# A change to a kernel

A Trainium2 kernel in raw Bass. Each change is traced through the code before it is run; then its result is given, and at the end why.

## The inputs

The reference program's inputs, by name, type and shape:

~~~text
x: float32 [16, 512, 128]
adj: int32 [16, 512, 512]
L0_gnn_W: float32 [128, 128]
L0_gnn_a: float32 [1, 256]
L1_gnn_W: float32 [128, 128]
L1_gnn_a: float32 [256, 1]
L2_gnn_W_w: float32 [128, 128]
L2_gnn_W_b: float32 [128]
L2_gnn_ai_w: float32 [1, 128]
L2_gnn_ai_b: float32 [1]
L2_gnn_aj_w: float32 [1, 128]
L2_gnn_aj_b: float32 [1]
L3_gnn_adj: float32 [1]
L3_gnn_weight: float32 [4, 128, 128]
L3_gnn_bias: float32 [128]
~~~

## The kernel

This version passes the check below. Parts that the changes do not touch are left out, as marked.

~~~python
from contextlib import ExitStack
import concourse.bass as bass
from concourse import mybir
F32 = mybir.dt.float32
BF16 = mybir.dt.bfloat16
I32 = mybir.dt.int32
ALU = mybir.AluOpType
ACT = mybir.ActivationFunctionType
AX = mybir.AxisListType
P = 128
G = 16
N = 512
D = 128
C = N // P
REL = 4
EPS = 1e-5
SLOPE = 0.2
R_MAX = 5.5e34
TINY = 1e-37
LAYERS = 3
S1, S2, DEG = 129, 130, 131
FIRST, ALL_STEPS = -4, 2 + G * (LAYERS + 1)
LAST_ATTENTION, ATTENTION_END = G * LAYERS - 4, G * LAYERS + 2
R_EIGHTY, EXPONENT, BIAS, Z, RZ = range(5)
class Item:
    def __init__(self, l, g, r):
        self.l, self.g, self.r, self.b = l, g, r % 4, r % 2
        self.done = g + (G * l + 1)
        self.of_layer = g + 1
def item(n):
    return Item(n // G, n % G, n % G) if n >= 0 else None
def build(nc, x, adj, adj_rows, w_in, w_out, a_in, b2, ab2, w3, b3, out):
    ctx = ExitStack()
    with ctx:
        def sb(name, shape, dt=F32):
            return ctx.enter_context(nc.sbuf_tensor(name, shape, dt))
        def pb(name, shape, dt=F32):
            return ctx.enter_context(nc.psum_tensor(name, shape, dt))
        sems = {}
        def sem(name):
            if name not in sems:
                sems[name] = ctx.enter_context(nc.semaphore(name))
            return sems[name]
        X = sb("X", [P, G, C, D])
        MT = sb("MT", [P, G, C, N], BF16)
# ... lines 46 to 52 left out
        x_sum = sb("x_sum", [P, 2])
        hx = sb("hx", [P, 4, C, 132])
        h_mean = sb("h_mean", [P, 2, D])
        h_scaled = sb("h_scaled", [P, 2, C, D])
        smax_own = sb("smax_own", [P, 2])
        smax = sb("smax", [P, 2])
        shifts = sb("shifts", [P, 2, 3])
        factors_raw = sb("factors_raw", [P, 2, 3, C])
        factors = sb("factors", [P, 2, 3, C])
        neg_d = sb("neg_d", [P, 2, C])
        q_rows = sb("q_rows", [P, 2, N])
        edge = sb("edge", [P, C, N])
        PT = sb("PT", [P, 2, C, N])
        col_tmp = sb("col_tmp", [P, 2, 5, C])
        col_full = sb("col_full", [P, G, C])
# ... lines 68 to 78 left out
        neg_mean = sb("neg_mean", [P, 2, C])
        offset = sb("offset", [P, 2, C])
        elu_low_arg = sb("elu_low_arg", [P, C, D])
        centered = sb("centered", [P, C, D])
# ... lines 83 to 105 left out
        b2_ab = sb("b2_ab", [P, 2])
        shift_add = sb("shift_add", [P, LAYERS, 3])
# ... lines 108 to 110 left out
        rows_ps = pb("rows_ps", [P, N])
        o_ps = [pb(f"o_ps{b}", [P, C, 256]) for b in range(2)]
# ... lines 113 to 115 left out
        def pipeline(slot, begin, end, items):
            for n in range(begin, end):
                slot(lambda k, n=n: item(n + k) if n + k < items else None, n)
        def last_layers(attention_slot, relation_slot):
            def slot(at, n):
                if n < ATTENTION_END:
                    attention_slot(lambda k: at(k) if at(k) and at(k).l < LAYERS else None, n)
                relation_slot(lambda k: at(k) if at(k) and at(k).l == LAYERS else None, n)
            return slot
        def halves(it):
            return it.of_layer + (G if it.l == 2 else 0)
        def landed(it):
            return 16 * (it.g // 4 + 1)
        def settle(eng):
            eng.wait_ge(sem("ready"), 1)
        def not_binary(eng):
            eng.wait_ge(sem("flag"), 1)
            return eng.value_load(flag_int[0:1, 0:1], min_val=0, max_val=1) > 0
        @block.sync
        def _(sp):
            def load(it):
                if it.g >= 2:
                    sp.wait_ge(sem("mask"), it.of_layer - 2)
                    sp.wait_ge(sem("flag_sum"), it.of_layer - 2)
                sp.dma_start(adj_in[:, it.b, :, :], adj[it.g, :, :, :]).then_inc(sem(f"adj_in{it.r}"), 16)
            def load_x(it):
                sp.dma_start(X[:, it.g, :, :], x[it.g, :, :, :]).then_inc(sem(f"x_in{it.r}"), 16)
# ... lines 143 to 164 left out
        W_IN = 16 * 6
        @block.gpsimd
        def _(pool):
# ... lines 168 to 175 left out
            def mean(it):
# ... lines 177 to 179 left out
                elif it.g >= 2:
                    pool.wait_ge(sem("residual"), it.done - 2)
                pool.wait_ge(sem("h_mean"), halves(it))
                if it.l == 0:
                    pool.wait_ge(sem("empty_row"), it.of_layer)
                pool.tensor_tensor(mean_term[:, it.b, :, :],
                                   h_mean[:, it.b, :].unsqueeze(1).broadcast_to([P, C, D]),
                                   empty_row[:, it.g, :].unsqueeze(2).broadcast_to([P, C, D]),
                                   ALU.mult).then_inc(sem("mean_raw"), 1)
                if it.l == 2:
                    pool.wait_ge(sem("mean_raw"), halves(it))
                    pool.tensor_tensor(mean_term[:, it.b, :, :], mean_term[:, it.b, :, :],
                                       bias2_less_one[:, :].unsqueeze(1).broadcast_to([P, C, D]),
                                       ALU.add).then_inc(sem("mean_term"), 1)
            def add_residual(it):
                if it.g >= 2:
                    pool.wait_ge(sem("y_sum"), it.done - 2)
                pool.wait_ge(sem(f"x_in{it.r}"), landed(it))
                pool.wait_ge(sem("mean_raw"), it.done)
                pool.tensor_tensor(residual[:, it.b, :, :], X[:, it.g, :, :], mean_term[:, it.b, :, :],
                                   ALU.add).then_inc(sem("residual"), 1)
            def scale_h(it):
                pool.wait_ge(sem("rz_col"), it.of_layer)
                pool.wait_ge(sem("att"), it.done - 2)
                pool.tensor_tensor(h_scaled[:, it.b, :, :], hx[:, it.r, :, 1:1 + D],
                                   col_tmp[:, it.b, RZ, :].unsqueeze(2).broadcast_to([P, C, D]),
                                   ALU.mult).then_inc(sem("h_scaled"), 1)
            def find_rstd(it):
                pool.wait_ge(sem("mean_var"), it.done)
                pool.tensor_tensor(var_eps[:, it.b, :], mean_var[:, it.b, :, 1], eps_tile[:], ALU.add)\
                    .then_inc(sem("var_eps"), 1)
                pool.wait_ge(sem("var_eps"), it.done)
                pool.tensor_tensor(rstd[:, it.b, :], var_eps[:, it.b, :], neg_half[:], ALU.pow)\
                    .then_inc(sem("rstd"), 1)
            def find_offset(it):
                pool.tensor_tensor(neg_mean[:, it.b, :], mean_var[:, it.b, :, 0], minus_one[:], ALU.mult)\
                    .then_inc(sem("neg_mean"), 1)
                pool.wait_ge(sem("rstd"), it.done)
                pool.wait_ge(sem("neg_mean"), it.of_layer)
                pool.tensor_tensor(offset[:, it.b, :], neg_mean[:, it.b, :], rstd[:, it.b, :], ALU.mult)\
                    .then_inc(sem("offset"), 1)
            def normalize(it):
                if it.l > 0 or it.g >= 1:
                    pool.wait_ge(sem("x_new"), it.done - 1)
                pool.tensor_tensor(centered[:, :, :], y[:, it.b, :, :],
                                   mean_var[:, it.b, :, 0].unsqueeze(2).broadcast_to([P, C, D]),
                                   ALU.subtract).then_inc(sem("centered"), 1)
                pool.wait_ge(sem("centered"), it.done)
                pool.wait_ge(sem("rstd"), it.done)
                pool.tensor_tensor(X[:, it.g, :, :], centered[:, :, :],
                                   rstd[:, it.b, :].unsqueeze(2).broadcast_to([P, C, D]),
                                   ALU.mult).then_inc(sem("x_new"), 1)
            def elu_low(it):
                pool.wait_ge(sem("elu_exp"), it.done - G)
                pool.tensor_tensor(elu_exp[:, :, :], elu_exp[:, :, :], X[:, it.g, :, :], ALU.add)\
                    .then_inc(sem("elu_low"), 1)
                if it.l == 1:
                    pool.wait_ge(sem("elu_high"), it.of_layer)
                    pool.wait_ge(sem("elu_low"), it.of_layer)
                    pool.tensor_tensor(y[:, it.b, :, :], elu_high[:, :, :], elu_exp[:, :, :], ALU.add)\
                        .then_inc(sem("y_sum"), 1)
            def attention_slot(at, n):
                if at(-1) and at(-1).l == 1:
                    elu_low(at(-1))
                if at(1) and at(1).l != 1:
                    mean(at(1))
                if at(-1) and at(-1).l == 2:
                    elu_low(at(-1))
                if at(-2) and at(-2).l == 2:
                    find_rstd(at(-2))
                if at(-2):
                    normalize(at(-2))
                if at(-1) and at(-1).l != 2:
                    find_rstd(at(-1))
                if at(1) and at(1).l == 0:
                    add_residual(at(1))
                if at(1) and at(1).l == 1:
                    scale_h(at(1))
            def relation_slot(at, n):
                if at(1):
                    it = at(1)
                    pool.wait_ge(sem("y_sum"), it.done - 2)
                    pool.tensor_tensor(residual[:, it.b, :, :], X[:, it.g, :, :],
                                       bias3[:, :].unsqueeze(1).broadcast_to([P, C, D]),
                                       ALU.add).then_inc(sem("residual"), 1)
                if at(-1):
                    find_rstd(at(-1))
                    find_offset(at(-1))
            pipeline(attention_slot, FIRST, LAST_ATTENTION, G * LAYERS)
            pool.wait_ge(sem("w_late"), 32)
            with pool.If(not_binary(pool)):
                pipeline(attention_slot, LAST_ATTENTION, ATTENTION_END, G * LAYERS)
                with pool.Fori(0, G) as g:
                    pool.wait_ge(sem("x_new"), g + (G * 2 + 1))
                    pool.wait_ge(sem("rel_x_new"), g + 1)
                    pool.tensor_copy(x_cur[:, :, :], X[:, g, :, :]).then_inc(sem("rel_x_cur"), 1)
                    pool.tensor_tensor(residual[:, 0, :, :], X[:, g, :, :],
                                       bias3[:, :].unsqueeze(1).broadcast_to([P, C, D]),
                                       ALU.add).then_inc(sem("rel_residual"), 1)
                    pool.wait_ge(sem("rel_mean_var"), g + 1)
                    pool.tensor_tensor(neg_mean[:, 0, :], mean_var[:, 0, :, 0], minus_one[:], ALU.mult)\
# ... lines 281 to 293 left out
        def _(pe):
# ... lines 295 to 302 left out
            def transpose_x(rows):
                for c in range(C):
                    last = pe.transpose(xT_ps[:, c * P:(c + 1) * P], rows[:, c, :], ident[:])
                return last
            def next_transpose(it):
                if it.l > 0 or it.g >= 1:
                    pe.wait_ge(sem("xT"), it.done - 1)
                if it.l == 0:
                    pe.wait_ge(sem(f"x_in{it.r}"), landed(it))
                else:
                    pe.wait_ge(sem("x_new"), it.done - G)
                transpose_x(X[:, it.g, :, :]).then_inc(sem("xT_ps"), 1)
            def project(it):
# ... lines 316 to 318 left out
                        pe.wait_ge(sem("hx"), it.done - 1)
# ... lines 320 to 323 left out
                    pe.wait_ge(sem("hx"), it.done - 1)
# ... lines 325 to 337 left out
                if it.l == 0:
                    for ic in range(C):
                        for jc in range(C):
                            last = pe.matmul(h_ps[:, ic, 130:131], MT[:, it.g, jc, ic * P:(ic + 1) * P],
                                             ones_bf[:, 0:1], start=(jc == 0), stop=(jc == C - 1))
                last.then_inc(sem("h_ps"), 1)
            def spread_max(it):
                pe.wait_ge(sem("smax_own"), it.done)
                pe.transpose(smax_ps, smax_own[:, it.b:it.b + 1].broadcast_to([P, P]), ident[:])\
                    .then_inc(sem("smax_ps"), 1)
            def spread_rows(it):
                if it.l == 1:
                    pe.wait_ge(sem("hx"), it.done)
                else:
                    pe.wait_ge(sem("factors"), halves(it))
                if it.l > 0 or it.g >= 1:
                    pe.wait_ge(sem("edge"), (it.done - 1) * C)
                for c in range(C):
                    col = hx[:, it.r, c, S1:S1 + 1] if it.l == 1 else factors[:, it.b, 0, c:c + 1]
                    last = pe.transpose(rows_ps[:, c * P:(c + 1) * P], col.broadcast_to([P, P]), ident[:])
                last.then_inc(sem("rows_ps"), 1)
            def attend(it):
                pe.wait_ge(sem("PT"), it.done * C)
                if it.l == 1:
                    pe.wait_ge(sem("h_scaled"), it.of_layer)
                for ic in range(C):
                    for jc in range(C):
                        lhsT = PT[:, it.b, jc, ic * P:(ic + 1) * P]
                        if it.l == 1:
                            last = pe.matmul(o_ps[it.b][:, ic, 1:1 + D], lhsT, h_scaled[:, it.b, jc, :],
                                             start=(jc == 0), stop=(jc == C - 1))
                        else:
                            last = pe.matmul(o_ps[it.b][:, ic, 0:1 + D], lhsT, hx[:, it.r, jc, 0:1 + D],
                                             start=(jc == 0), stop=(jc == C - 1))
                last.then_inc(sem("att"), 1)
            def attention_slot(at, n):
                if at(1):
                    spread_rows(at(1))
                if at(2):
                    spread_max(at(2))
                if n == G - 2:
                    pe.wait_ge(sem("flag_own"), 1)
                    pe.wait_ge(sem("xT"), at(3).done)
                    pe.transpose(xT_ps[:, 0:P], flag_own[:, 0:1].broadcast_to([P, P]), ident[:])\
                        .then_inc(sem("flag_ps"), 1)
                    pe.wait_ge(sem("flag_max"), 1)
                if at(4):
                    next_transpose(at(4))
                if at(3):
                    project(at(3))
                if at(0):
                    attend(at(0))
            def relate(o, g, r, first, final):
                for ic in range(C):
                    for jc in range(C):
                        for part in range(3):
                            last = pe.matmul(o[:, ic, 1:1 + D], MT[:, g, jc, ic * P:(ic + 1) * P],
                                             split[:, r, part, jc, :], start=(first and jc == 0 and part == 0),
                                             stop=(final and jc == C - 1 and part == 2),
                                             skip_group_check=not (first and final))
                return last
            def relation_slot(at, n):
                if at(4):
                    next_transpose(at(4))
                if at(3):
                    project(at(3))
                if at(0):
                    it = at(0)
                    pe.wait_ge(sem("split"), it.of_layer)
                    if it.g < 2:
                        pe.wait_ge(sem("y_lin"), G - 1 + it.g)
                    else:
                        pe.wait_ge(sem("y_sum"), it.done - 2)
                    relate(o_ps[it.b], it.g, it.r, True, True).then_inc(sem("att"), 1)
# ... lines 412 to 432 left out
        def _(act):
# ... lines 434 to 444 left out
            def take_xT(it):
                act.wait_ge(sem("xT_ps"), it.done)
                if it.l > 0 or it.g >= 2:
                    act.wait_ge(sem("h_ps"), it.done - 2)
                extra = dict(accum_out=x_sum[:, it.b:it.b + 1]) if it.l in (0, 2) else {}
                act.activation(xT[:, it.b, :], xT_ps[:], ACT.Copy, **extra).then_inc(sem("xT"), 1)
            def take_h(it):
                act.wait_ge(sem("h_ps"), it.done)
                if it.l == LAYERS:
                    act.copy(split[:, it.r, 0, :, :], h_ps[:, :, 0:D]).then_inc(sem("split_hi"), 1)
                    return
                if it.l in (0, 2):
                    if it.l > 0 or it.g >= 2:
                        act.wait_ge(sem("mean_raw"), halves(it) - 2)
                    act.activation(h_mean[:, it.b, :].rearrange("p (e d) -> p e d", e=2), h_mean_ps, ACT.Copy,
                                   scale=1.0 / N).then_inc(sem("h_mean"), 1)
                width = 131 if it.l == 0 else 130
                act.copy(hx[:, it.r, :, 1:1 + width], h_ps[:, :, 0:width]).then_inc(sem("hx"), 1)
            def node_factors(it):
                act.wait_ge(sem("shifts"), halves(it))
                for f, (s, scale) in enumerate(((S1, 1 - SLOPE), (S2, 1.0), (S2, SLOPE))):
                    last = act.activation(factors_raw[:, it.b, f, :], hx[:, it.r, :, s], ACT.Exp,
                                          scale=scale, bias=shifts[:, it.b, f:f + 1])
                last.then_inc(sem("factors_raw"), 1)
            def take_rows(it):
                act.wait_ge(sem("rows_ps"), it.done)
                if it.g >= 1:
                    act.wait_ge(sem("edge_lin"), (it.of_layer - 1) * C)
                act.copy(q_rows[:, 0, :], rows_ps[:])
                act.activation(q_rows[:, 1, :], rows_ps[:], ACT.Copy, scale=SLOPE).then_inc(sem("rows_taken"), 1)
            def edges(it, cs):
                if cs[0] == 0:
                    if it.l == 1:
                        act.wait_ge(sem("col_bias"), it.of_layer)
                    else:
                        act.wait_ge(sem("rows_ps"), it.done)
                        act.wait_ge(sem("neg_d"), halves(it))
                for c in cs:
                    if it.l == 1:
                        act.wait_ge(sem("edge_lin"), (it.of_layer - 1) * C + (c + 1))
                        act.activation(edge[:, c, :], edge[:, c, :], ACT.Exp, bias=col_tmp[:, it.b, BIAS, c:c + 1],
                                       scale=col_full[:, it.g, c:c + 1]).then_inc(sem("edge"), 1)
                    else:
                        if it.l > 0 or it.g >= 1:
                            act.wait_ge(sem("PT"), (it.done - 2) * C + (c + 1))
                        act.activation(edge[:, c, :], rows_ps[:], ACT.Relu, bias=neg_d[:, it.b, c:c + 1],
                                       scale=factors[:, it.b, 1, c:c + 1]).then_inc(sem("edge"), 1)
            def elu(it):
                if it.l > 1 or it.g >= 1:
                    act.wait_ge(sem("elu_exp"), it.done - (G + 1))
                if it.l == 1:
                    act.wait_ge(sem("att"), it.done)
                    lin_ps = o_ps[it.b][:, :, 1:1 + D]
                    act.activation(elu_low_arg[:, :, :], lin_ps, ACT.Relu, scale=-1.0)\
                        .then_inc(sem("elu_low_arg"), 1)
                    act.wait_ge(sem("y_sum"), it.done - 1)
                    act.activation(elu_high[:, :, :], lin_ps, ACT.Relu).then_inc(sem("elu_high_raw"), 1)
                else:
                    act.wait_ge(sem("y_lin"), it.of_layer)
                    act.activation(elu_low_arg[:, :, :], lin[:, it.b, :, :], ACT.Relu, scale=-1.0,
                                   bias=minus_one[:, 0:1]).then_inc(sem("elu_low_arg"), 1)
                    act.wait_ge(sem("y_sum"), it.done - 1)
                act.wait_ge(sem("elu_low_arg"), it.done - G)
                act.activation(elu_exp[:, :, :], elu_low_arg[:, :, :], ACT.Exp, scale=-1.0)\
                    .then_inc(sem("elu_exp"), 1)
                if it.l == 1:
                    act.wait_ge(sem("elu_high_raw"), it.of_layer)
                    act.activation(elu_high[:, :, :], elu_high[:, :, :], ACT.Identity, bias=minus_one[:, 0:1])\
                        .then_inc(sem("elu_high"), 1)
            def normalize(b, g, offset_sem, done, name):
                act.wait_ge(offset_sem, done)
                for c in range(C):
                    last = act.activation(X[:, g, c, :], y[:, b, c, :], ACT.Identity, bias=offset[:, b, c:c + 1],
                                          scale=rstd[:, b, c:c + 1])
                last.then_inc(sem(name), 1)
            def flag(it):
                act.wait_ge(sem(f"adj_in{it.r}"), landed(it))
                if it.g >= 1:
                    act.wait_ge(sem("flag_sum"), it.of_layer - 1)
                act.activation(square_out[:, :], adj_in[:, it.b, :, :].rearrange("p c i -> p (c i)"), ACT.Square,
                               bias=minus_half[:, 0:1], accum_out=flag_sum[:, it.g, :])\
                    .then_inc(sem("flag_sum"), 1)
            def attention_slot(at, n):
                if at(1) and at(1).l == 1:
                    take_rows(at(1))
                if at(-1) and at(-1).l == 1:
                    elu(at(-1))
                if at(1):
                    edges(at(1), (0, 1))
                if at(2) and at(2).l in (0, 2):
                    node_factors(at(2))
                if at(-1) and at(-1).l == 2:
                    elu(at(-1))
                if at(1):
                    edges(at(1), (2, 3))
                if at(3):
                    take_h(at(3))
                if at(4):
                    take_xT(at(4))
                if at(4) and at(4).l == 0:
                    flag(at(4))
            def relation_slot(at, n):
                if at(4):
                    take_xT(at(4))
                if at(3):
                    take_h(at(3))
                if at(-2):
                    it = at(-2)
                    if n == G * LAYERS + 2:
                        act.wait_ge(sem("x_new"), G * LAYERS)
                    normalize(it.b, it.g, sem("offset"), it.of_layer, "x_new")
                    act.wait_ge(sem("x_new"), it.done)
                    act.dma_start(out[it.g, :, :, :], X[:, it.g, :, :]).then_inc(sem("out"), 16)
                if at(3):
                    it = at(3)
                    act.wait_ge(sem("split_rest"), it.of_layer)
                    act.copy(split[:, it.r, 1, :, :], rest[:, :, :]).then_inc(sem("split_mid"), 1)
# ... lines 562 to 577 left out
        def _(dve):
            dve.memset(minus_half[:], -0.5)
            dve.memset(ones_bf[:], 1.0).then_inc(sem("ready"), 1)
            dve.memset(shift_add[:], 0.0)
            for f, value in enumerate((1 - SLOPE, -1.0, -SLOPE, -SLOPE, -1.0)):
                dve.memset(shift_k[:, f:f + 1], value)
            dve.memset(hx[:, :, :, 0:1], 1.0).then_inc(sem("ones"), 1)
            dve.wait_ge(sem("wa"), 1)
            dve.tensor_scalar(bias2_less_one[:, :], bias2[:, :], -1.0, None, ALU.add)
            dve.tensor_tensor(b2_ab[:, :], b2_a[:, :], ab2_sb[:, :], ALU.add).then_inc(sem("b2_ab"), 1)
            dve.wait_ge(sem("b2_ab"), 1)
            dve.wait_ge(sem("ones"), 1)
            dve.tensor_scalar(shift_add[:, 2, 0:1], b2_ab[:, 0:1], b2_ab[:, 1:2], 1 - SLOPE, ALU.add,
                              ALU.mult).then_inc(sem("shift_add"), 1)
            dve.wait_ge(sem("shift_add"), 1)
            def mask(it):
                dve.wait_ge(sem(f"adj_in{it.r}"), landed(it))
                dve.tensor_scalar(MT[:, it.g, :, :], adj_in[:, it.b, :, :], 0, None, ALU.not_equal)\
                    .then_inc(sem("mask"), 1)
            def own_max(it):
                dve.wait_ge(sem("hx"), it.done)
                if it.l == 0:
                    dve.tensor_scalar(empty_row[:, it.g, :], hx[:, it.r, :, DEG], 0.0, None, ALU.is_equal)\
                        .then_inc(sem("empty_row"), 1)
                if it.l == 1:
                    dve.tensor_scalar(col_tmp[:, it.b, R_EIGHTY, :], hx[:, it.r, :, S2], 1 - SLOPE, None,
                                      ALU.mult).then_inc(sem("r_eighty"), 1)
                s = S1 if it.l == 1 else S2
                dve.tensor_reduce(smax_own[:, it.b:it.b + 1], hx[:, it.r, :, s], AX.X, ALU.max)\
                    .then_inc(sem("smax_own"), 1)
            def take_max(it):
                dve.wait_ge(sem("smax_ps"), it.done)
                dve.tensor_reduce(smax[:, it.b:it.b + 1], smax_ps, AX.XY, ALU.max).then_inc(sem("smax"), 1)
            def node_shifts(it):
                dve.wait_ge(sem("smax"), it.done)
                if it.l in (0, 2):
                    dve.scalar_tensor_tensor(out=shifts[:, it.b, :], in0=shift_k[:, 0:3],
                                             scalar=smax[:, it.b:it.b + 1], in1=shift_add[:, it.l, :],
                                             op0=ALU.mult, op1=ALU.add).then_inc(sem("shifts"), 1)
                else:
                    dve.scalar_tensor_tensor(out=shifts[:, it.b, 0:2], in0=shift_k[:, 3:5],
                                             scalar=smax[:, it.b:it.b + 1], in1=shift_add[:, 1, 0:2],
                                             op0=ALU.mult, op1=ALU.add).then_inc(sem("col_shifts"), 1)
            def exponents(it):
                t = col_tmp[:, it.b, :, :]
                dve.wait_ge(sem("col_shifts"), it.of_layer)
                dve.wait_ge(sem("r_eighty"), it.of_layer)
                dve.scalar_tensor_tensor(out=t[:, EXPONENT, :], in0=t[:, R_EIGHTY, :],
                                         scalar=shifts[:, it.b, 0:1],
                                         in1=shifts[:, it.b, 1:2].broadcast_to([P, C]),
                                         op0=ALU.add, op1=ALU.min).then_inc(sem("exponent"), 1)
            def node_factors(it):
                dve.wait_ge(sem("factors_raw"), halves(it))
                dve.tensor_scalar(factors[:, it.b, :, :], factors_raw[:, it.b, :, :], R_MAX, TINY, ALU.min,
                                  ALU.max).then_inc(sem("factors"), 1)
                dve.tensor_scalar(neg_d[:, it.b, :], factors_raw[:, it.b, 2, :], -1.0, -TINY, ALU.mult, ALU.min)\
                    .then_inc(sem("neg_d"), 1)
            def column_terms(it):
                t = col_tmp[:, it.b, :, :]
                dve.wait_ge(sem("exponent"), it.of_layer)
                dve.tensor_tensor(t[:, BIAS, :], t[:, EXPONENT, :], col_full[:, it.g, :], ALU.mult)\
                    .then_inc(sem("col_bias"), 1)
                dve.wait_ge(sem("rows_taken"), it.of_layer)
                for c in range(C):
                    dve.scalar_tensor_tensor(out=edge[:, c, :], in0=q_rows[:, 1, :], scalar=t[:, R_EIGHTY, c:c + 1],
                                             in1=q_rows[:, 0, :], op0=ALU.subtract, op1=ALU.max)\
                        .then_inc(sem("edge_lin"), 1)
            def weights(it, cs):
                if cs[0] == 0 and (it.l > 0 or it.g >= 2):
                    dve.wait_ge(sem("att"), it.done - 2)
                for c in cs:
                    dve.wait_ge(sem("edge"), (it.done - 1) * C + (c + 1))
                    m = MT[:, it.g, c, :]
                    if it.l == 1:
                        dve.scalar_tensor_tensor(out=PT[:, it.b, c, :], in0=m, scalar=empty_col[:, it.g, c:c + 1],
                                                 in1=edge[:, c, :], op0=ALU.max, op1=ALU.mult,
                                                 accum_out=col_tmp[:, it.b, Z, c:c + 1]).then_inc(sem("PT"), 1)
                    else:
                        extra = dict(accum_out=col_sum[:, it.b, c:c + 1]) if it.l == 0 else {}
                        dve.scalar_tensor_tensor(out=PT[:, it.b, c, :], in0=edge[:, c, :],
                                                 scalar=factors[:, it.b, 2, c:c + 1], in1=m, op0=ALU.add,
                                                 op1=ALU.mult, **extra).then_inc(sem("PT"), 1)
            def find_empty_columns(it):
                dve.wait_ge(sem("PT"), it.done * C)
                dve.tensor_scalar(empty_col[:, it.g, :], col_sum[:, it.b, :], 0.0, None, ALU.is_equal)\
                    .then_inc(sem("empty_col"), 1)
            def column_sums(it):
                dve.wait_ge(sem("PT"), it.done * C)
                z = col_tmp[:, it.b, Z, :]
                dve.tensor_scalar(z, z, TINY, None, ALU.max).then_inc(sem("z_col"), 1)
            def column_factors(it):
                dve.wait_ge(sem("z_col"), it.of_layer)
                dve.reciprocal(col_tmp[:, it.b, RZ, :], col_tmp[:, it.b, Z, :]).then_inc(sem("rz_col"), 1)
            def row_sums(it):
                dve.wait_ge(sem("att"), it.done)
                dve.tensor_scalar(z_row[:, it.b, :], o_ps[it.b][:, :, 0], TINY, None, ALU.max)\
                    .then_inc(sem("z_row"), 1)
            def row_factors(it):
                dve.wait_ge(sem("z_row"), halves(it))
                dve.reciprocal(rz_row[:, it.b, :], z_row[:, it.b, :]).then_inc(sem("rz_row"), 1)
            def take_out(it):
                o = o_ps[it.b]
                if it.l not in (0, 2):
                    dve.wait_ge(sem("att"), it.done)
                if it.l == 2:
                    dve.wait_ge(sem("y_sum"), it.done - 2)
                elif it.l > 0 or it.g >= 2:
                    dve.wait_ge(sem("x_new"), it.done - 2)
# ... lines 686 to 701 left out
            def add_elu(it):
                dve.wait_ge(sem("elu_low"), it.done - G)
                dve.wait_ge(sem("x_new"), it.done - 2)
                dve.scalar_tensor_tensor(out=y[:, it.b, :, :], in0=lin[:, it.b, :, :], scalar=-1.0,
                                         in1=elu_exp[:, :, :], op0=ALU.max, op1=ALU.add).then_inc(sem("y_sum"), 1)
            def moments(b, y_sem, stats_sem, done):
                dve.wait_ge(y_sem, done)
                for c in range(C):
                    last = dve.bn_stats(stats[:, c, :], y[:, b, c, :])
                last.then_inc(stats_sem, 1)
            def mean_and_variance(b, stats_sem, done, name):
                settle(dve)
                dve.wait_ge(stats_sem, done)
                for c in range(C):
                    last = dve.bn_aggr(mean_var[:, b, c, :], stats[:, c, :])
                last.then_inc(sem(name), 1)
            def finish(it):
                if it.l > 0 or it.g >= 1:
                    dve.wait_ge(sem("mean_var"), it.done - 1)
                moments(it.b, sem("y_sum"), sem("stats"), it.done)
            def aggregate(it):
                mean_and_variance(it.b, sem("stats"), it.done, "mean_var")
# ... lines 724 to 746 left out
            def attention_slot(at, n):
                if n == G - 1:
                    with dve.If(not_binary(dve)):
                        rebuild_masks()
                    dve.wait_ge(sem("empty_col"), G)
                    dve.tensor_scalar(col_full[:, :, :], empty_col[:, :, :], -1.0, 1.0, ALU.mult, ALU.add)\
                        .then_inc(sem("col_full"), 1)
                    dve.wait_ge(sem("col_full"), 1)
                if at(-1) and at(-1).l in (0, 2):
                    row_sums(at(-1))
                if at(2):
                    take_max(at(2))
                if at(-1) and at(-1).l in (0, 2):
                    row_factors(at(-1))
                if at(2):
                    node_shifts(at(2))
                if at(1) and at(1).l == 1:
                    column_terms(at(1))
                if at(2) and at(2).l == 1:
                    exponents(at(2))
                if at(-1) and at(-1).l != 1:
                    take_out(at(-1))
                if at(-2) and at(-2).l == 2:
                    add_elu(at(-2))
                    finish(at(-2))
                if at(1):
                    weights(at(1), (0, 1))
                if at(4) and at(4).l == 0:
                    mask(at(4))
                if at(2) and at(2).l in (0, 2):
                    node_factors(at(2))
                if at(-2) and at(-2).l == 2:
                    aggregate(at(-2))
                if at(-1) and at(-1).l != 2:
                    finish(at(-1))
                if at(1):
                    weights(at(1), (2, 3))
                if at(3):
                    own_max(at(3))
                if at(1) and at(1).l == 1:
                    column_sums(at(1))
                if at(-1) and at(-1).l != 2:
                    aggregate(at(-1))
                if at(1) and at(1).l == 0:
                    find_empty_columns(at(1))
                if at(1) and at(1).l == 1:
                    column_factors(at(1))
                if n == G - 3:
                    dve.wait_ge(sem("flag_sum"), G)
                    dve.tensor_reduce(flag_own[:, 0:1], flag_sum[:, :, 0], AX.X, ALU.max).then_inc(sem("flag_own"), 1)
                    dve.wait_ge(sem("flag_ps"), 1)
                    dve.tensor_reduce(flag_own[:, 1:2], xT_ps[:, 0:P], AX.X, ALU.max).then_inc(sem("flag_max"), 1)
                    dve.wait_ge(sem("flag_max"), 1)
                    dve.tensor_scalar(flag_int[:, :], flag_own[:, 1:2], 0.25 * C * N, None, ALU.is_gt)\
                        .then_inc(sem("flag"), 1)
            def relation_slot(at, n):
                if at(3):
                    it = at(3)
                    dve.wait_ge(sem("split_hi"), it.of_layer)
                    if it.g >= 1:
                        dve.wait_ge(sem("split"), it.of_layer - 1)
                    dve.tensor_tensor(rest[:, :, :], h_ps[:, :, 0:D], split[:, it.r, 0, :, :], ALU.subtract)\
                        .then_inc(sem("split_rest"), 1)
                if at(-1):
                    take_out(at(-1))
                    finish(at(-1))
                    aggregate(at(-1))
                if at(3):
                    dve.wait_ge(sem("split_mid"), it.of_layer)
                    dve.tensor_tensor(split[:, it.r, 2, :, :], rest[:, :, :], split[:, it.r, 1, :, :], ALU.subtract)\
                        .then_inc(sem("split"), 1)
# ... lines 818 to 849 left out
def kernel(x, adj, L0_gnn_W, L0_gnn_a, L1_gnn_W, L1_gnn_a, L2_gnn_W_w, L2_gnn_W_b, L2_gnn_ai_w, L2_gnn_ai_b,
# ... lines 851 to 870 left out
    args = [nc.dram_tensor(name, a.shape, mybir.dt.from_np(a.dtype), kind="ExternalInput").ap()
            for name, a in arrays.items()]
    out = nc.dram_tensor("out", (G, P, C, D), F32, kind="ExternalOutput").ap()
# ... lines 874 to 877 left out
~~~

## The check

Each version is built for the chip and then run in the instruction-level simulator with its race detector on. The run must end, and the outputs must be finite and agree with the reference within bounds. A version can fail by a data race, a semaphore race, a deadlock, NaN or inf, wrong values, a read of memory that it has not written, or a refusal by the build. The simulator fills memory that was never written with NaN and refuses most reads of bytes that still belong to an earlier tile.

## Change 1, to the kernel above

~~~diff
--- before.py
+++ after.py
@@ -15,12 +15,12 @@
 REL = 4
 EPS = 1e-5
 SLOPE = 0.2
-R_MAX = 5.5e34
+FLOOR = 1e-30
 TINY = 1e-37
 LAYERS = 3
 S1, S2, DEG = 129, 130, 131
 FIRST, ALL_STEPS = -4, 2 + G * (LAYERS + 1)
-LAST_ATTENTION, ATTENTION_END = G * LAYERS - 4, G * LAYERS + 2
+LAST_ATTENTION, ATTENTION_END = G * LAYERS - 4, G * LAYERS + 3
 R_EIGHTY, EXPONENT, BIAS, Z, RZ = range(5)
 class Item:
     def __init__(self, l, g, r):
@@ -53,13 +53,12 @@
         x_sum = sb("x_sum", [P, 2])
         hx = sb("hx", [P, 4, C, 132])
         h_mean = sb("h_mean", [P, 2, D])
-        h_scaled = sb("h_scaled", [P, 2, C, D])
+        h_scaled = sb("h_scaled", [P, 2, C, 132])
         smax_own = sb("smax_own", [P, 2])
         smax = sb("smax", [P, 2])
         shifts = sb("shifts", [P, 2, 3])
         factors_raw = sb("factors_raw", [P, 2, 3, C])
         factors = sb("factors", [P, 2, 3, C])
-        neg_d = sb("neg_d", [P, 2, C])
         q_rows = sb("q_rows", [P, 2, N])
         edge = sb("edge", [P, C, N])
         PT = sb("PT", [P, 2, C, N])
@@ -199,10 +198,16 @@
                 pool.tensor_tensor(residual[:, it.b, :, :], X[:, it.g, :, :], mean_term[:, it.b, :, :],
                                    ALU.add).then_inc(sem("residual"), 1)
             def scale_h(it):
-                pool.wait_ge(sem("rz_col"), it.of_layer)
-                pool.wait_ge(sem("att"), it.done - 2)
-                pool.tensor_tensor(h_scaled[:, it.b, :, :], hx[:, it.r, :, 1:1 + D],
-                                   col_tmp[:, it.b, RZ, :].unsqueeze(2).broadcast_to([P, C, D]),
+                if it.l == 1:
+                    pool.wait_ge(sem("rz_col"), it.of_layer)
+                    by, first = col_tmp[:, it.b, RZ, :], 1
+                else:
+                    pool.wait_ge(sem("factors"), halves(it))
+                    by, first = factors[:, it.b, 2, :], 0
+                if it.l > 0 or it.g >= 2:
+                    pool.wait_ge(sem("att"), it.done - 2)
+                pool.tensor_tensor(h_scaled[:, it.b, :, first:1 + D], hx[:, it.r, :, first:1 + D],
+                                   by.unsqueeze(2).broadcast_to([P, C, 1 + D - first]),
                                    ALU.mult).then_inc(sem("h_scaled"), 1)
             def find_rstd(it):
                 pool.wait_ge(sem("mean_var"), it.done)
@@ -212,19 +217,19 @@
                 pool.tensor_tensor(rstd[:, it.b, :], var_eps[:, it.b, :], neg_half[:], ALU.pow)\
                     .then_inc(sem("rstd"), 1)
             def find_offset(it):
+                done = it.g + 1 + G * ((it.l > 0) + (it.l > 2))
                 pool.tensor_tensor(neg_mean[:, it.b, :], mean_var[:, it.b, :, 0], minus_one[:], ALU.mult)\
                     .then_inc(sem("neg_mean"), 1)
                 pool.wait_ge(sem("rstd"), it.done)
-                pool.wait_ge(sem("neg_mean"), it.of_layer)
+                pool.wait_ge(sem("neg_mean"), done)
                 pool.tensor_tensor(offset[:, it.b, :], neg_mean[:, it.b, :], rstd[:, it.b, :], ALU.mult)\
                     .then_inc(sem("offset"), 1)
             def normalize(it):
-                if it.l > 0 or it.g >= 1:
-                    pool.wait_ge(sem("x_new"), it.done - 1)
+                pool.wait_ge(sem("x_new"), it.done - 1)
                 pool.tensor_tensor(centered[:, :, :], y[:, it.b, :, :],
                                    mean_var[:, it.b, :, 0].unsqueeze(2).broadcast_to([P, C, D]),
                                    ALU.subtract).then_inc(sem("centered"), 1)
-                pool.wait_ge(sem("centered"), it.done)
+                pool.wait_ge(sem("centered"), it.of_layer)
                 pool.wait_ge(sem("rstd"), it.done)
                 pool.tensor_tensor(X[:, it.g, :, :], centered[:, :, :],
                                    rstd[:, it.b, :].unsqueeze(2).broadcast_to([P, C, D]),
@@ -247,18 +252,22 @@
                     elu_low(at(-1))
                 if at(-2) and at(-2).l == 2:
                     find_rstd(at(-2))
-                if at(-2):
+                    find_offset(at(-2))
+                if at(-2) and at(-2).l == 1:
                     normalize(at(-2))
                 if at(-1) and at(-1).l != 2:
                     find_rstd(at(-1))
+                if at(-1) and at(-1).l == 0:
+                    find_offset(at(-1))
                 if at(1) and at(1).l == 0:
                     add_residual(at(1))
-                if at(1) and at(1).l == 1:
+                if at(1):
                     scale_h(at(1))
             def relation_slot(at, n):
                 if at(1):
                     it = at(1)
                     pool.wait_ge(sem("y_sum"), it.done - 2)
+                    pool.wait_ge(sem("x_new"), it.done - G)
                     pool.tensor_tensor(residual[:, it.b, :, :], X[:, it.g, :, :],
                                        bias3[:, :].unsqueeze(1).broadcast_to([P, C, D]),
                                        ALU.add).then_inc(sem("residual"), 1)
@@ -350,25 +359,23 @@
                     pe.wait_ge(sem("hx"), it.done)
                 else:
                     pe.wait_ge(sem("factors"), halves(it))
-                if it.l > 0 or it.g >= 1:
-                    pe.wait_ge(sem("edge"), (it.done - 1) * C)
+                last = item(it.done - 2)
+                if last and last.l == 1:
+                    pe.wait_ge(sem("rows_taken"), last.of_layer)
+                elif last:
+                    pe.wait_ge(sem("PT"), last.done * C)
                 for c in range(C):
                     col = hx[:, it.r, c, S1:S1 + 1] if it.l == 1 else factors[:, it.b, 0, c:c + 1]
                     last = pe.transpose(rows_ps[:, c * P:(c + 1) * P], col.broadcast_to([P, P]), ident[:])
                 last.then_inc(sem("rows_ps"), 1)
             def attend(it):
                 pe.wait_ge(sem("PT"), it.done * C)
-                if it.l == 1:
-                    pe.wait_ge(sem("h_scaled"), it.of_layer)
+                pe.wait_ge(sem("h_scaled"), it.done)
+                first = 1 if it.l == 1 else 0
                 for ic in range(C):
                     for jc in range(C):
-                        lhsT = PT[:, it.b, jc, ic * P:(ic + 1) * P]
-                        if it.l == 1:
-                            last = pe.matmul(o_ps[it.b][:, ic, 1:1 + D], lhsT, h_scaled[:, it.b, jc, :],
-                                             start=(jc == 0), stop=(jc == C - 1))
-                        else:
-                            last = pe.matmul(o_ps[it.b][:, ic, 0:1 + D], lhsT, hx[:, it.r, jc, 0:1 + D],
-                                             start=(jc == 0), stop=(jc == C - 1))
+                        last = pe.matmul(o_ps[it.b][:, ic, first:1 + D], PT[:, it.b, jc, ic * P:(ic + 1) * P],
+                                         h_scaled[:, it.b, jc, first:1 + D], start=(jc == 0), stop=(jc == C - 1))
                 last.then_inc(sem("att"), 1)
             def attention_slot(at, n):
                 if at(1):
@@ -462,7 +469,7 @@
                 act.copy(hx[:, it.r, :, 1:1 + width], h_ps[:, :, 0:width]).then_inc(sem("hx"), 1)
             def node_factors(it):
                 act.wait_ge(sem("shifts"), halves(it))
-                for f, (s, scale) in enumerate(((S1, 1 - SLOPE), (S2, 1.0), (S2, SLOPE))):
+                for f, (s, scale) in enumerate(((S1, SLOPE - 1), (S2, 1 - SLOPE), (S2, SLOPE))):
                     last = act.activation(factors_raw[:, it.b, f, :], hx[:, it.r, :, s], ACT.Exp,
                                           scale=scale, bias=shifts[:, it.b, f:f + 1])
                 last.then_inc(sem("factors_raw"), 1)
@@ -474,21 +481,11 @@
                 act.activation(q_rows[:, 1, :], rows_ps[:], ACT.Copy, scale=SLOPE).then_inc(sem("rows_taken"), 1)
             def edges(it, cs):
                 if cs[0] == 0:
-                    if it.l == 1:
-                        act.wait_ge(sem("col_bias"), it.of_layer)
-                    else:
-                        act.wait_ge(sem("rows_ps"), it.done)
-                        act.wait_ge(sem("neg_d"), halves(it))
+                    act.wait_ge(sem("col_bias"), it.of_layer)
                 for c in cs:
-                    if it.l == 1:
-                        act.wait_ge(sem("edge_lin"), (it.of_layer - 1) * C + (c + 1))
-                        act.activation(edge[:, c, :], edge[:, c, :], ACT.Exp, bias=col_tmp[:, it.b, BIAS, c:c + 1],
-                                       scale=col_full[:, it.g, c:c + 1]).then_inc(sem("edge"), 1)
-                    else:
-                        if it.l > 0 or it.g >= 1:
-                            act.wait_ge(sem("PT"), (it.done - 2) * C + (c + 1))
-                        act.activation(edge[:, c, :], rows_ps[:], ACT.Relu, bias=neg_d[:, it.b, c:c + 1],
-                                       scale=factors[:, it.b, 1, c:c + 1]).then_inc(sem("edge"), 1)
+                    act.wait_ge(sem("edge_lin"), it.g * C + (c + 1))
+                    act.activation(edge[:, c, :], edge[:, c, :], ACT.Exp, bias=col_tmp[:, it.b, BIAS, c:c + 1],
+                                   scale=col_full[:, it.g, c:c + 1]).then_inc(sem("edge"), 1)
             def elu(it):
                 if it.l > 1 or it.g >= 1:
                     act.wait_ge(sem("elu_exp"), it.done - (G + 1))
@@ -517,6 +514,11 @@
                     last = act.activation(X[:, g, c, :], y[:, b, c, :], ACT.Identity, bias=offset[:, b, c:c + 1],
                                           scale=rstd[:, b, c:c + 1])
                 last.then_inc(sem(name), 1)
+            def take_norm(it):
+                if it.l > 0 and it.g == 0:
+                    act.wait_ge(sem("x_new"), it.done - 1)
+                done = it.g + 1 + G * ((it.l > 0) + (it.l > 2))
+                normalize(it.b, it.g, sem("offset"), done, "x_new")
             def flag(it):
                 act.wait_ge(sem(f"adj_in{it.r}"), landed(it))
                 if it.g >= 1:
@@ -529,14 +531,18 @@
                     take_rows(at(1))
                 if at(-1) and at(-1).l == 1:
                     elu(at(-1))
-                if at(1):
+                if at(1) and at(1).l == 1:
                     edges(at(1), (0, 1))
                 if at(2) and at(2).l in (0, 2):
                     node_factors(at(2))
                 if at(-1) and at(-1).l == 2:
                     elu(at(-1))
-                if at(1):
+                if at(1) and at(1).l == 1:
                     edges(at(1), (2, 3))
+                if at(-2) and at(-2).l == 0:
+                    take_norm(at(-2))
+                if at(-3) and at(-3).l == 2:
+                    take_norm(at(-3))
                 if at(3):
                     take_h(at(3))
                 if at(4):
@@ -550,9 +556,7 @@
                     take_h(at(3))
                 if at(-2):
                     it = at(-2)
-                    if n == G * LAYERS + 2:
-                        act.wait_ge(sem("x_new"), G * LAYERS)
-                    normalize(it.b, it.g, sem("offset"), it.of_layer, "x_new")
+                    take_norm(it)
                     act.wait_ge(sem("x_new"), it.done)
                     act.dma_start(out[it.g, :, :, :], X[:, it.g, :, :]).then_inc(sem("out"), 16)
                 if at(3):
@@ -579,7 +583,7 @@
             dve.memset(minus_half[:], -0.5)
             dve.memset(ones_bf[:], 1.0).then_inc(sem("ready"), 1)
             dve.memset(shift_add[:], 0.0)
-            for f, value in enumerate((1 - SLOPE, -1.0, -SLOPE, -SLOPE, -1.0)):
+            for f, value in enumerate((SLOPE - 1, SLOPE - 1, -SLOPE, -SLOPE, -1.0)):
                 dve.memset(shift_k[:, f:f + 1], value)
             dve.memset(hx[:, :, :, 0:1], 1.0).then_inc(sem("ones"), 1)
             dve.wait_ge(sem("wa"), 1)
@@ -587,7 +591,7 @@
             dve.tensor_tensor(b2_ab[:, :], b2_a[:, :], ab2_sb[:, :], ALU.add).then_inc(sem("b2_ab"), 1)
             dve.wait_ge(sem("b2_ab"), 1)
             dve.wait_ge(sem("ones"), 1)
-            dve.tensor_scalar(shift_add[:, 2, 0:1], b2_ab[:, 0:1], b2_ab[:, 1:2], 1 - SLOPE, ALU.add,
+            dve.tensor_scalar(shift_add[:, 2, 0:1], b2_ab[:, 0:1], b2_ab[:, 1:2], SLOPE - 1, ALU.add,
                               ALU.mult).then_inc(sem("shift_add"), 1)
             dve.wait_ge(sem("shift_add"), 1)
             def mask(it):
@@ -628,10 +632,8 @@
                                          op0=ALU.add, op1=ALU.min).then_inc(sem("exponent"), 1)
             def node_factors(it):
                 dve.wait_ge(sem("factors_raw"), halves(it))
-                dve.tensor_scalar(factors[:, it.b, :, :], factors_raw[:, it.b, :, :], R_MAX, TINY, ALU.min,
+                dve.tensor_scalar(factors[:, it.b, :, :], factors_raw[:, it.b, :, :], 1.0, FLOOR, ALU.min,
                                   ALU.max).then_inc(sem("factors"), 1)
-                dve.tensor_scalar(neg_d[:, it.b, :], factors_raw[:, it.b, 2, :], -1.0, -TINY, ALU.mult, ALU.min)\
-                    .then_inc(sem("neg_d"), 1)
             def column_terms(it):
                 t = col_tmp[:, it.b, :, :]
                 dve.wait_ge(sem("exponent"), it.of_layer)
@@ -643,19 +645,22 @@
                                              in1=q_rows[:, 0, :], op0=ALU.subtract, op1=ALU.max)\
                         .then_inc(sem("edge_lin"), 1)
             def weights(it, cs):
-                if cs[0] == 0 and (it.l > 0 or it.g >= 2):
-                    dve.wait_ge(sem("att"), it.done - 2)
+                if cs[0] == 0:
+                    if it.l > 0 or it.g >= 2:
+                        dve.wait_ge(sem("att"), it.done - 2)
+                    if it.l != 1:
+                        dve.wait_ge(sem("rows_ps"), it.done)
                 for c in cs:
-                    dve.wait_ge(sem("edge"), (it.done - 1) * C + (c + 1))
                     m = MT[:, it.g, c, :]
                     if it.l == 1:
+                        dve.wait_ge(sem("edge"), it.g * C + (c + 1))
                         dve.scalar_tensor_tensor(out=PT[:, it.b, c, :], in0=m, scalar=empty_col[:, it.g, c:c + 1],
                                                  in1=edge[:, c, :], op0=ALU.max, op1=ALU.mult,
                                                  accum_out=col_tmp[:, it.b, Z, c:c + 1]).then_inc(sem("PT"), 1)
                     else:
                         extra = dict(accum_out=col_sum[:, it.b, c:c + 1]) if it.l == 0 else {}
-                        dve.scalar_tensor_tensor(out=PT[:, it.b, c, :], in0=edge[:, c, :],
-                                                 scalar=factors[:, it.b, 2, c:c + 1], in1=m, op0=ALU.add,
+                        dve.scalar_tensor_tensor(out=PT[:, it.b, c, :], in0=rows_ps[:],
+                                                 scalar=factors[:, it.b, 1, c:c + 1], in1=m, op0=ALU.max,
                                                  op1=ALU.mult, **extra).then_inc(sem("PT"), 1)
             def find_empty_columns(it):
                 dve.wait_ge(sem("PT"), it.done * C)
~~~

### Trace

1. Hunks in order.
- Constants: `R_MAX` becomes `FLOOR`; `ATTENTION_END` becomes 51.
- Buffers: `h_scaled` is widened to 132 columns; `neg_d` is removed.
- Pool `scale_h`: now serves every layer; layers 0 and 2 read `factors[:, it.b, 2, :]`.
- Pool `find_offset`: its own count on `neg_mean`.
- Pool `normalize`: layer 1 only; `centered` counts by layer.
- Pool slots: offsets for layers 0 and 2, scaling for all, an `x_new` wait in `relation_slot`.
- PE `spread_rows`: waits `rows_taken` or `PT` instead of `edge`.
- PE `attend`: reads `h_scaled` always.
- ACT: `node_factors` scales change; `edges` is for layer 1 only; `take_norm` is new.
- DVE: `shift_k`, `shift_add`, clipping, and `weights` reading `rows_ps`.

2. Space and operands. `h_scaled` grows by 2*4*4*4 = 128 bytes per partition, and `neg_d` frees 32, so growth is small. `in0=rows_ps[:]` is a PSUM input and `in1=m` is in SBUF; the PSUM rule in the Trainium skill allows VectorE one tensor input from PSUM. Pool reads only SBUF in `scale_h`. These operands are legal.

3. Arithmetic. Let z = s1+s2 and M the maximum of s2. The three factors are exp(-0.8(s1+M)), exp(0.8(s2-M)) and exp(0.2(s2-M)). The product max(f0,f1)*f2 equals exp(max(z,0.2z)) divided by exp(s1+M). That divisor depends on the row alone and cancels through column 0 of `h_scaled`, which holds 1*f2. If f0 exceeds 1 it is clipped to 1, while f1 is at most 1, so the row is still proportional. Column 0 of `hx` comes from the `ones` memset, made by DVE before it raises any `factors`. The values hold, and `col_sum` stays positive unless a column is masked out.

4. Does the `edge` count agree? Only layer 1 raises it now, four per item. For g=0 the wait is 1..4, for g=7 it is 29..32, for g=15 it is 61..64. `edge_lin` has the same counts. Reuse of `edge` by the next `column_terms` follows `column_sums`, which waits `PT` up to `it.done * C` in the previous slot.

5. `rows_ps` reuse. `item(it.done - 2)` is the previous item, because `it.done` is its index plus 1. Item 0 gets None; item 1 waits `PT` 4; item 16 waits `PT` 64; item 17 waits `rows_taken` 1; item 32 waits `rows_taken` 16; item 33 waits `PT` 132. PE therefore never writes the bank while DVE or ACT still reads it. The name `last` is reassigned only after its use.

6. `x_new` passes from ACT (layer 0) to Pool (layer 1) to ACT (layers 2 and 3). Can increments of two engines mix? Pool's first `normalize`, item 16, waits 16. ACT's `take_norm` for item 32 waits 32, and item 48 waits 48. Each handover is ordered, which closes the semaphore question.

7. `offset` and `neg_mean` counts: layer 0 gives 1..16, layer 2 gives 17..32, layer 3 gives 33..48. Item 47 gets its offset in Pool slot 49 and is normalized in ACT slot 50, which `ATTENTION_END` = 51 includes. `rstd` and `offset` of item k are rewritten for k+2 only after `mean_var` of k+2. Where item k+2 is in layer 0, 2 or the relation layer, that follows a DVE wait on `x_new` of item k: in `take_out` for layer 0 and the relation layer, in `add_elu` for layer 2.

8. Is there a cycle? In slot n, layer 0, ACT's `take_norm(n-2)` needs Pool's slot n-1 offset, which needs DVE's `mean_var` of slot n-1. DVE's `take_out(n-1)` needs `x_new` of item n-3, from ACT slot n-1. Pool's `scale_h(n)` in slot n-1 needs `factors` from DVE slot n-2 and `att` from PE slot n-2. All edges run backwards in time on the printed lines.

9. `hx` has a new reader, Pool. ACT's `take_h(n+2)` overwrites item n-2's slot after PE's `project(n+2)` in slot n-1. PE issued `attend(n-2)` in slot n-2 after its wait on `h_scaled` for that item. That reader is covered, and `h_scaled` itself is guarded by `att` at `it.done - 2`.

10. `factors` also has a new reader: Pool reads `factors[:, b, 2, :]` for item n at the end of its slot n-1. DVE writes `dve.tensor_scalar(factors[:, it.b, :, :], ...)` for item n+2, same b, in slot n. What makes DVE wait for Pool's read? Take n=4, so the write is for item 6.
- `row_sums(3)` waits `att` 4, which implies `h_scaled` 4, item 3 only.
- `weights(5)` waits `att` 4 and `rows_ps` 6. PE's `spread_rows(5)` waits `PT` 20, and precedes `attend(4)`, where PE waits `h_scaled` 5.
- `smax_ps` 7 comes from `spread_max(6)`, also before `attend(4)`.
- `take_out(3)` waits `x_new` 2; item 1's offset is Pool slot 2, before `scale_h(4)` in Pool slot 3.
- `factors_raw` 7 follows `shifts` 7, which is DVE's own work.

11. Could an indirect path supply it? ACT reaches `node_factors(6)` after `take_h(6)`, which waits `mean_raw` 5. That is `mean(4)`, at the start of Pool slot 3, while `scale_h(4)` is at its end. `take_h(7)`, which waits `mean_raw` 6 of Pool slot 4, is after `node_factors(6)` in ACT's queue. The mask input depends on `mask` and `flag_sum`, with no Pool step. No printed line orders the read before the write.

12. Layer 2 has the same shape: `add_elu(n-2)` waits `elu_low(n-2)`, raised in Pool slot n-1 ahead of `scale_h(n)`. `take_out` and `project` are partly left out; their printed waits do not name `h_scaled`, and the unseen lines are not guessed at.

13. Was the earlier use covered? The removed ACT `edges` read `factors[:, it.b, 1]`, and DVE's `weights` waited `edge` afterwards; PE's read of row 0 is followed by the `rows_ps` wait. The Pool read has no such return edge. The Trainium skill's overview states that engines run independently and that unsynchronised access to the same memory is a hazard.

14. Weighing. The rest is closed, including the sensitive `x_new` handover. The open fault is the read of `factors` row 2 by Pool against DVE's rewrite two items later, from item 2 onward in layers 0 and 2. In practice the read is likely early, so values may come out right, but the order is missing and the race detector should report it. A data race is forecast, with remaining doubt over the omitted lines.

Verdict before the run: it fails with a data race (chance of passing: 27 in 100).

### Result

The version failed with a data race.

~~~text
RaceCondition: Single-core race (core 0)
WRITE(factors) without proper synchronization with prior op READ(factors) which is Pool instruction #13, but this WRITE is only synchronized with Pool instructions through #11.
Prior Instruction I-215 :  PL TensorTensor wait:S[factors]>=1 out=[dt.float32@h_scaled_set:[[1056, 128], [132, 4], [1, 129]]] in=[dt.float32@hx_set:[[2112, 128], [132, 4], [1, 129]], dt.float32@factors_set+8:[[24, 128], [1, 4], [0, 129]]] op=AluOpType.mult  update:S[h_scaled]++1
Current Instruction I-6582 : DVE TensorScalarPtr wait:S[factors_raw]>=3 out=[dt.float32@factors_set:[[24, 128], [1, 12]]] in=[dt.float32@factors_raw_set:[[24, 128], [1, 12]], 1, 0.000000000000000000000000000001] op0=AluOpType.min reverse0=False op1=AluOpType.max reverse1=False apply_transpose=False is_tensor_scalar_addr=False is_scalar_tensor_tensor=False is_tensor_tensor_scan=False negate_second_output=False  update:S[factors]++1
~~~

## Trying a fix

Step 10 found this fault. Pool I-215, waiting `factors` 1, is item 0's `scale_h`, its instruction #13; DVE I-6582, waiting `factors_raw` 3, rewrites that half for item 2, ordered only through Pool #11. DVE's `node_factors` needs `h_scaled` at `it.done - 2`, Pool's own completion count.

~~~diff
--- before.py
+++ after.py
@@ -633,4 +633,6 @@
             def node_factors(it):
                 dve.wait_ge(sem("factors_raw"), halves(it))
+                if it.l > 0 or it.g >= 2:
+                    dve.wait_ge(sem("h_scaled"), it.done - 2)
                 dve.tensor_scalar(factors[:, it.b, :, :], factors_raw[:, it.b, :, :], 1.0, FLOOR, ALU.min,
                                   ALU.max).then_inc(sem("factors"), 1)
~~~

`h_scaled` rises once per item in every attention layer, so item 2 waits 1 and item 32 waits 31. The awaited scaling lies in Pool slot n-1 and the write in DVE slot n; its printed inputs come from slots before n, so no cycle is visible. Only Pool raises the count, and no memory is added. The remaining risk is a later race that the first one hid, perhaps at the layer changes or in omitted lines. Chance of passing: 83 in 100.

The patched version passed the check.

The run confirms that the `h_scaled` wait closes the reported race and brings no deadlock in the simulator; the patched version was not run on a chip. It cures the fault and keeps the whole change, giving up the overlap of DVE's rewrite with Pool's read. Items 32 and 33 are ordered more than needed: they wait for layer-1 scalings, which do not read `factors`.

## Why change 1 failed

The rule is that a write to a reused half of a buffer must be ordered after every engine's earlier read of it, and the code's two values of `it.b` make that, within a layer, the read two items back. In the passing kernel Pool did not read `factors`; the readers on engines other than DVE, ACT and PE, were covered by the `edge` and `rows_ps` waits.

A chip would be exposed too: the Trainium skill's architecture page says engines run in parallel and calls unsynchronised access to one memory a real hazard. Whether the write would actually overtake the read there was not run.

The trace in hindsight. The forecast was right, and step 10 decided it. Step 11 found the closest indirect path, `mean_raw`, which stops at `mean`, ahead of `scale_h` in Pool's queue.

Step 9's "`hx` has a new reader, Pool" is false: the old `scale_h` already read `hx[:, it.r, :, 1:1 + D]` for layer 1. Step 14's "from item 2 onward in layers 0 and 2" is too wide: items 32 and 33 rewrite what items 14 and 15 read. `weights(31)`, ahead of `node_factors(32)`, waits `att` 30, so those reads are done.

Step 3's first factor, exp(-0.8(s1+M)), is right for layer 0 only: in layer 2 its exponent also takes in `shift_add[:, 2, 0:1]`, which the step leaves out.

Step 12's layer-2 claim partly rests on left-out lines and is not shown by the message. The pass of the patched version settles the doubts on cycles, `x_new` and `offset` for the simulator.

To carry over. When a change lets another engine read a double-buffered tile, follow the waits on the writer's queue ahead of its next write to that half and check that one of them covers that read's completion, directly or through another engine; a wait reaching an earlier instruction on the reader's queue does not.
